# A change to a kernel

A Trainium2 kernel in raw Bass. Each change is traced through the code before it is run; then its result is given, and at the end why.

## The inputs

From the reference program:

~~~python
kernel_name = 'mk_gps_d2_gnn_r16_e8c618'
~~~

The reference program's inputs, by name, type and shape:

~~~text
x: float32 [3125, 256]
src: int32 [100000]
dst: int32 [100000]
edge_type_64: int32 [100000]
edge_weight: float32 [100000]
edge_weight_n2: float32 [100000]
L0_gnn_query_emb: float32 [256]
L0_gnn_Wq: float32 [256, 256]
L0_gnn_bq: float32 [256]
L0_gnn_Wk: float32 [256, 256]
L0_gnn_bk: float32 [256]
L0_gnn_Wv: float32 [256, 256]
L0_gnn_bv: float32 [256]
L0_gnn_rel_w: float32 [64, 64]
L0_gnn_Wo: float32 [256, 256]
L0_gnn_bo: float32 [256]
L0_gnn_gamma: float32 [256]
L0_gnn_beta: float32 [256]
L0_mix_Wq: float32 [4, 256, 256]
L0_mix_Wk: float32 [4, 256, 256]
L0_mix_Wv: float32 [4, 256, 256]
L0_mix_Wo: float32 [4, 256, 256]
L0_mix_bo: float32 [4, 256]
L0_mix_ln1_g: float32 [4, 256]
L0_mix_ln1_b: float32 [4, 256]
L0_mix_W1: float32 [4, 256, 1024]
L0_mix_b1: float32 [4, 1024]
L0_mix_W2: float32 [4, 1024, 256]
L0_mix_b2: float32 [4, 256]
L0_mix_ln2_g: float32 [4, 256]
L0_mix_ln2_b: float32 [4, 256]
L0_ffn_gate_w: float32 [256, 16]
L0_ffn_gate_b: float32 [16]
L0_ffn_w1: float32 [16, 256, 512]
L0_ffn_w2: float32 [16, 256, 512]
L0_ffn_w3: float32 [16, 512, 256]
L1_gnn_gamma: float32 [256]
L1_gnn_beta: float32 [256]
L1_gnn_W_in: float32 [256, 256]
L1_gnn_b_in: float32 [256]
L1_gnn_W_out: float32 [256, 256]
L1_gnn_b_out: float32 [256]
L1_gnn_W_x2i: float32 [512, 512]
L1_gnn_b_x2i: float32 [512]
L1_gnn_W_h2h: float32 [256, 512]
L1_mix_Wqkv: float32 [1536, 256]
L1_mix_Wout: float32 [256, 512]
L1_mix_bout: float32 [256]
L1_ffn_attention_mask: float32 [8, 1, 1, 256]
L1_ffn_wr: float32 [256, 1]
L1_ffn_br: float32 [1]
L1_ffn_w1: float32 [256, 1024]
L1_ffn_b1: float32 [1024]
L1_ffn_w2: float32 [1024, 256]
L1_ffn_b2: float32 [256]
~~~

## The kernel

This version passes the check below. Parts that the changes do not touch are left out, as marked.

~~~python
import struct
import concourse.bass as bass
from concourse import mybir
from contextlib import ExitStack
F32 = mybir.dt.float32
BF16 = mybir.dt.bfloat16
I32 = mybir.dt.int32
ALU = mybir.AluOpType
ACT = mybir.ActivationFunctionType
AX = mybir.AxisListType
ds = bass.ds
N = 3125
D = 256
P = 128
NT = -(-N // P)
# ... lines 16 to 18 left out
EP = 125
EC = E // EP
LAYERS = 4
# ... lines 22 to 32 stand in the diff
RB = 240
SR = RB // 2
MT = 8
# ... lines 36 to 40 left out
HEADS, HD, NREL = 4, 64, 64
NX, HX, PICK = 16, 512, 2
XT = (PICK * N + NX * (P - 1)) // P
BIG = 1e30
EPS = 1e-5
def need(eng, sem, value):
    if not isinstance(value, int) or value > 0:
        eng.wait_ge(sem, value)
# ... lines 49 to 57 left out
def at(t):
    return ds(t, 1)
# ... lines 60 to 65 left out
        sb = lambda name, shape, dt=F32: k.sb(c, "l_" + name, shape, dt)
# ... lines 67 to 69 left out
        self.W = sb("W", [P, 2, 2 * LI])
# ... lines 71 to 77 left out
        self.bd = sb("bd", [P, P])
# ... lines 79 to 186 left out
        for ch in range(2):
# ... lines 188 to 190 left out
class Kernel:
# ... lines 192 to 195 left out
    def sb(self, ctx, name, shape, dt=F32):
        return ctx.enter_context(self.nc.sbuf_tensor(name, shape, dt))
    def pb(self, ctx, name, shape, dt=F32):
        return ctx.enter_context(self.nc.psum_tensor(name, shape, dt))
# ... lines 200 to 218 left out
        self.identf = identf = self.sb(c, "identf", [P, P])
# ... lines 220 to 223 left out
        self.eps = eps = self.sb(c, "eps", [P, 1])
# ... lines 225 to 247 left out
    def finish_stats(self, dve, st, mean, var, n):
        dve.tensor_tensor(mean, st[:, 0:n, 1], st[:, 0:n, 4], ALU.subtract)
        dve.tensor_tensor(var, st[:, 0:n, 2], st[:, 0:n, 5], ALU.add)
        dve.drain()
        dve.tensor_tensor(mean, mean, mean, ALU.mult)
        dve.tensor_scalar(var, var, 1.0 / D, None, ALU.mult)
        dve.drain()
        dve.scalar_tensor_tensor(out=var, in0=mean, scalar=0.25, in1=var, op0=ALU.mult, op1=ALU.add)
        dve.drain()
        dve.tensor_tensor(mean, st[:, 0:n, 1], st[:, 0:n, 4], ALU.add)
        dve.drain()
        return dve.tensor_scalar(mean, mean, 0.5, None, ALU.mult)
# ... lines 260 to 267 left out
    def norm_x(self):
        nc, a, XN, RES = self.nc, self.a, self.XN, self.RES
        z_tail, s_in, s_st, s_sd, s_xn = (self.sem(f"x_{x}") for x in ("z", "in", "st", "sd", "xn"))
        with ExitStack() as c:
            X = self.sb(c, "x_X", [P, NT, D])
            st = self.sb(c, "x_stats", [P, NT, 6])
# ... lines 274 to 300 left out
    def prepare_edges(self):
# ... lines 302 to 307 left out
        K, SG, SP = self.KEYS, self.SG, self.SP
        with ExitStack() as c:
# ... lines 310 to 312 left out
            DI, SI, TI = sb("di", [P, SW], I32), sb("si", [P, SW], I32), sb("ti", [P, SW], I32)
# ... lines 314 to 323 left out
            with nc.Block() as block:
# ... lines 325 to 352 left out
                def _(dve):
# ... lines 354 to 367 left out
                    dve.tensor_copy(self.REC[:, :, 6:], CPI[:, 0:1].bitcast(F32).unsqueeze(1).to_broadcast([EP, EC, 2]))
                    dve.tensor_copy(ior[:, :, :], self.iota_t[0:EP, 0:P].unsqueeze(2).to_broadcast([EP, P, HC]))
# ... lines 370 to 376 stand in the diff
                    dve.tensor_scalar(live(YI), live(DI), P - 1, None, ALU.bitwise_and)
                    dve.drain()
# ... lines 379 to 384 left out
                    for b in range(EC // HC):
# ... lines 386 to 388 left out
                        dve.tensor_tensor(oht[:, b % 2, :, :], dt[:, cols].unsqueeze(1).to_broadcast([EP, NT, HC]), ior[:, 0:NT, :], ALU.is_equal).then_inc(s_oh, 1)
# ... lines 390 to 429 left out
                    more = lambda j: K[:, 0, EC + j * NT * ROW:EC + (j + 1) * NT * ROW].rearrange("p (t j) -> p t j", j=ROW)
# ... lines 431 to 436 left out
                def _(act):
                    for h in range(2):
                        act.wait_ge(s_ct, h + 1)
                        whole = min(4, EC // P - 4 * h)
                        cells = lambda x: x.rearrange("p (q n) -> p q n", n=P)[:, 0:whole, 0:EP]
# ... lines 442 to 564 left out
    def order_rows(self):
# ... lines 566 to 569 left out
        VB, DLC, NDR, blk = self.VB, self.DLC, self.NDR, self.blk
        with ExitStack() as c:
            sb = lambda name, shape, dt=F32: self.sb(c, "k_" + name, shape, dt)
            DI, SI, TI, YI = (sb(x, [P, SW], I32) for x in ("di", "si", "ti", "yi"))
# ... lines 574 to 578 left out
            with nc.Block() as block:
# ... lines 580 to 594 left out
                def _(dve):
# ... lines 596 to 604 left out
                    first = DI[:, :].rearrange("p (r j) -> p r j", j=ROW)[:, :, 0]
# ... lines 606 to 635 left out
    def place_pairs(self, pool, count):
        for _ in range(count):
            if self.placed < EC:
                i = self.placed
                half = 0 if i < ALONE else i % 2
                if i == 0:
                    pool.wait_ge(self.s_zero[0], 16 * FILL)
                if i == ALONE + 1 - ALONE % 2:
                    pool.wait_ge(self.s_zero[1], 16 * FILL)
                need(pool, self.s_sc[half], 16 * self.landed[half])
                pool.indirect_dma_start(self.pairs[half], bass.IndirectOffsetOnAxis(self.FARC[:, i:i + 1].bitcast(I32), 0),
                                        self.REC[:, i, 0:4].bitcast(F32), None, compute_op=ALU.add).then_inc(self.s_sc[half], 16)
                self.placed += 1
                self.landed[half] += 1
# ... lines 650 to 658 left out
    def project(self):
        nc, a, XN = self.nc, self.a, self.XN
# ... lines 661 to 665 left out
        with ExitStack() as c:
            W, bias, q01 = self.pW, self.pbias, self.q01
# ... lines 668 to 673 left out
            with nc.Block() as block:
                @block.sync
                def _(sp):
# ... lines 677 to 680 left out
                            sp.dma_start(self.kv_tab[ds(t * P, P), :].rearrange("p (j d) -> p j d", j=2), kv[:, r % 2, :, :]).then_inc(s_out[r % 2], 16)
                    steps(sp, NT, NU, 1, step)
                    sp.wait_ge(s_out[0], 16 * (NT - NT // 2))
# ... lines 684 to 690 stand in the diff
                    dve.drain()
                    dve.sem_inc(s_q, 1)
                    def step(i, u):
                        on, t, r = tile(i, u, 2, NU, NT)
                        if on:
# ... lines 696 to 700 left out
                            dve.tensor_tensor(qf[:, 0, :], pqk[b][:, 0:D], bias[:, 0, :], ALU.add).then_inc(s_vq, 1)
# ... lines 702 to 741 left out
    def att_rows(self, keep):
# ... lines 743 to 745 left out
        s_set, s_rel, s_oh, s_q, s_k, s_sc, s_d, s_ex, s_va, s_vw, s_a, s_ev = (n(f"a_{x}") for x in (
# ... lines 747 to 752 left out
        with ExitStack() as c:
# ... lines 754 to 768 left out
            with nc.Block() as block:
                @block.sync
                def _(sp):
                    sp.dma_start(relf[:, :], a["L0_gnn_rel_w"]).then_inc(s_rel, 16)
                    def step(i, u):
                        on, t, r = tile(i, u, 0, UB, RB)
                        if on and r % HB2 == 0:
                            h = r // HB2
                            need(sp, s_oh, i * AHEAD + (h - AHEAD + 1))
                            sp.dma_start(dlb[:, h, :, :], self.dl_tab[ds(t * P, HB2 * P)].partition_broadcast(P)).then_inc(s_bc[h], 16)
                            sp.dma_start(tyb[:, h, :, :], self.ty_tab[ds(t * (ROW * P), HB2 * ROW * P)].partition_broadcast(NREL)).then_inc(s_bc[h], 16)
# ... lines 780 to 783 left out
                    steps(sp, RB, UB, 10, step)
                    for r in range(AU):
                        sp.wait_ge(s_out[r], 16 * (RB // AU))
                @block.gpsimd
                def _(pool):
# ... lines 789 to 795 stand in the diff
                            pool.wait_ge(s_clr, t + 1)
                        for j in range(ROW):
# ... lines 798 to 863 left out
                def _(pe):
# ... lines 865 to 867 left out
                    def step(i, u):
# ... lines 869 to 884 left out
                        if on:
                            pe.wait_ge(s_va, t + 1)
                            pe.wait_ge(s_vw, t + 1)
                            need(pe, s_ev, t - (NA - 1))
                            for e in range(ROW):
# ... lines 890 to 895 stand in the diff
        n = self.sem
        s_nd, s_ed, s_nb, s_mt, s_me, s_run, s_rt, s_rc, s_init, s_top, s_bt, s_dx, s_w = (n(f"n_{x}") for x in (
            "nd", "ed", "nb", "mt", "me", "run", "rt", "rc", "init", "top", "bt", "dx", "w"))
        s_oh, s_sc, s_pv, s_acc = (n(f"n_{x}") for x in ("oh", "sc", "pv", "acc"))
# ... lines 900 to 951 stand in the diff
                    dve.tensor_tensor(PEN[:, 0, 0:1], NDR[:, 0:1], pe2[:, 0:1], ALU.not_equal)
                    dve.tensor_tensor(PEN[:, 1, NR - 1:], NDR[:, NR - 1:], pe2[:, 1:2], ALU.not_equal)
                    dve.drain()
                    dve.tensor_scalar(PEN[:, :, :], PEN[:, :, :], -BIG, None, ALU.mult)
                    for f in range(2):
                        dve.wait_ge(s_mt, f + 1)
                        dve.tensor_copy(MT[0:SR, :, f * P:(f + 1) * P], pt[f][0:SR, :].rearrange("p (h r) -> p h r", h=HEADS))
                    dve.drain()
# ... lines 960 to 978 stand in the diff
                    for s in range(2):
                        for h in range(HEADS):
                            dve.tensor_tensor_scan(SCN[:, s, h, dirs[s]], PEN[:, s, dirs[s]], MT[:, h, dirs[s]], init[:, s * 4 + h:s * 4 + h + 1], ALU.add, ALU.max)
                    dve.drain()
                    dve.tensor_tensor(MT[:, :, :], SCN[:, 0, :, :], SCN[:, 1, :, :], ALU.max).then_inc(s_top, 1)
                    for f in range(2):
                        dve.wait_ge(s_bt, f + 1)
# ... lines 986 to 991 stand in the diff
                    def step(i, u):
                        if u % UB == 0:
                            at_blk[0] = self.load_blocks(dve, regs, i * 2 + u // UB, 2)
                        on, t, r = tile(i, u, 0, 2 * UB, RB)
# ... lines 996 to 998 left out
                        on, t, r = tile(i, u, 2, 2 * UB, RB)
                        if on:
                            k = at_blk[0][u % UB]
# ... lines 1002 to 1017 stand in the diff
                    for f in range(2):
# ... lines 1019 to 1039 stand in the diff
                        if on:
                            pe.wait_ge(s_oh, t + 1)
# ... lines 1042 to 1048 stand in the diff
        parts = ACC[:, :, :].rearrange("p t (h d) -> p t h d", h=HEADS)
        total = parts[:, :, :, HD:].squeeze(3)
        n = self.sem
        s_x, s_xr, s_in, s_row, s_tr, s_tt, s_mm, s_g, s_st, s_sd = (n(f"o_{x}") for x in ("x", "xr", "in", "row", "tr", "tt", "mm", "g", "st", "sd"))
        with ExitStack() as c:
            sb = lambda name, shape, dt=F32: self.sb(c, "o_" + name, shape, dt)
            pb = lambda name, shape, dt=F32: self.pb(c, "o_" + name, shape, dt)
            X, VS = sb("X", [P, NT, D]), sb("VS", [P, NT, D])
            W, vec = sb("W", [P, 2, D]), sb("vec", [P, 3, D])
            none, rden = sb("none", [P, NT, HEADS]), sb("rden", [P, NT, HEADS])
            row, alt, rowT = sb("rows", [P, 2, D]), sb("alt", [P, D]), sb("rowT", [P, 2, 2, P])
            st, mean, rstd = sb("stats", [P, NT, 6]), sb("mean", [P, NT]), sb("rstd", [P, NT])
# ... lines 1061 to 1166 left out
    def load_back(self, eng, layer):
        w = lambda x: self.a["L0_mix_" + x][at(layer), :].squeeze(0)
        for first, size, x in ((4, 2, "ln2_g"), (6, 2, "ln2_b"), (8, 8, "b1")):
            eng.dma_start(self.cols[:, first:first + size], w(x).rearrange("(c p) -> p c", p=P)).then_inc(self.s_back, 16)
        for j, x in enumerate(("bo", "b2")):
            eng.dma_start(self.brow[:, j, :], w(x).partition_broadcast(P)).then_inc(self.s_back, 16)
        eng.dma_start(self.Wo[:, :, :], self.a["L0_mix_Wo"][at(layer), :, :].squeeze(0).rearrange("(c p) f -> p c f", p=P)).then_inc(self.s_back, 16)
    def mix0(self):
        nc, a, H = self.nc, self.a, self.RES
        MH, MD, FF, FC, GT = 8, 32, 1024, 8, 5
        SCALE = MD ** -0.25
        NG, GH = NT // GT, GT * P // 2
        n = self.sem
        names = ("wf", "st", "sd", "row", "tr", "tt", "mm", "qk", "v", "cm", "cmt", "dg", "cmb", "kd", "ek", "cx", "cn", "ct", "ctt", "m", "ms",
                 "qd", "qe", "qr", "qtr", "qt", "y", "h", "st2", "sd2", "frow", "ftr", "ftt", "u", "gel", "fy", "fh",
                 "c0", "c1", "dE", "dP", "dV")
        S = {x: n("m_" + x) for x in names}
        S0 = dict(zip(("pc0", "pc1", "pwf"), self.soft_sems("m_first", 3)))
        s = lambda x: S0[x] if x in S0 else S[x]
# ... lines 1186 to 1192 stand in the diff
            QK = sb("QK", [P, NT, 2 * D])
            VX = sb("VX", [P, NT, 2, P + 1])
            CM, cmT, dg, CMB = sb("CM", [P, D]), sb("cmT", [P, 2]), sb("dg", [P, 2, P]), sb("CMB", [P, D])
# ... lines 1196 to 1199 left out
            flat = VX[:, :, :, :].rearrange("p t c n -> p (t c n)")
# ... lines 1201 to 1204 left out
            frow = QK[:, 15:18, :].rearrange("p t c -> p (t c)")[:, 0:GT * D].rearrange("p (j d) -> p j d", j=GT)
# ... lines 1206 to 1211 left out
            edges = lambda layer, t: ds((layer * NT + t) * MT, MT)
# ... lines 1213 to 1217 left out
            for layer in range(LAYERS):
                def load_ffn(eng, done):
                    eng.dma_start(W1, a["L0_mix_W1"][at(layer), :, :].squeeze(0).rearrange("(c p) f -> p c f", p=P)).then_inc(s(done), 16)
                    eng.dma_start(W2, a["L0_mix_W2"][at(layer), :, :].squeeze(0).rearrange("(c p) f -> p c f", p=P)).then_inc(s(done), 16)
# ... lines 1222 to 1225 left out
                with nc.Block() as block:
# ... lines 1227 to 1240 left out
                    def _(sp):
                        if layer == 0:
                            self.fill(sp, EARLY, 2 * FILL)
                            sp.wait_ge(s("cx"), NT)
                        else:
                            def step(i, u):
                                on, t, r = tile(i, u, 0, NU, NT)
                                if on:
                                    if isinstance(t, int) and t == 2:
                                        self.load_back(sp, layer)
# ... lines 1251 to 1258 stand in the diff
                    @block.vector
                    def _(dve):
                        self.finish_stats(dve, st, mean[:, :], rstd[:, :], NT).then_inc(s("st"), 1)
                        dve.memset(CM[:, :], -BIG)
# ... lines 1263 to 1266 left out
                        def step(i, u):
                            on, t, r = tile(i, u, 0, NU, NT)
                            if on:
                                need(dve, s("tr"), t - 1)
                                dve.tensor_scalar(row[:, r % 2, :], H[:, at(t), :], mean[:, at(t)], rstd[:, at(t)],
                                                  ALU.subtract, ALU.mult).then_inc(s("row"), 1)
                                dve.wait_ge(s(f"{'' if layer else 'p'}c{r % 2}"), 16 * uses(i, u, 0, NU, 2) + 16)
# ... lines 1274 to 1318 left out
                        def step(i, u):
# ... lines 1320 to 1332 left out
                            if on0:
                                dve.tensor_tensor(mh(QD[:, b0, :]), mh(QK[:, at(t0), 0:D].squeeze(1)), qm[:, b0, :].unsqueeze(2).to_broadcast([P, MH, MD]), ALU.subtract).then_inc(s("qd"), 1)
                            dve.drain()
                            if on:
                                dve.tensor_tensor(mh(QE[:, b, :]), mh(QE[:, b, :]), qs[:, b, :].unsqueeze(2).to_broadcast([P, MH, MD]), ALU.mult).then_inc(s("qr"), 1)
                            on, t, r = tile(i, u, 3, NU, NT)
                            if on:
                                dve.wait_ge(s("y"), t + 1)
                                dve.tensor_tensor(H[:, at(t), :], H[:, at(t), :], py[r % 2], ALU.add).then_inc(s("h"), 1)
# ... lines 1342 to 1347 stand in the diff
                        dve.reciprocal(rstd[:, :], rstd[:, :])
                        dve.drain()
                        def rows(g):
                            for j in range(GT):
                                t = g * GT + j
                                need(dve, s("ftr"), t - GT + 1)
                                dve.tensor_scalar(frow[:, j, :], H[:, t, :], mean[:, t:t + 1], rstd[:, t:t + 1], ALU.subtract, ALU.mult).then_inc(s("frow"), 1)
                            dve.drain()
                            these = H[:, g * GT:(g + 1) * GT, :]
# ... lines 1357 to 1359 left out
                        for g in range(NG + 1):
                            for j in range(GT if g else 0):
                                t = (g - 1) * GT + j
                                dve.wait_ge(s("fy"), t + 1)
                                dve.tensor_tensor(H[:, t, :], H[:, t, :], py[j % 2], ALU.add).then_inc(s("fh"), 1)
# ... lines 1365 to 1373 left out
                    def _(act):
# ... lines 1375 to 1391 left out
                        def step(i, u):
                            on, t, r = tile(i, u, 0, NU, NT)
                            if on:
                                act.wait_ge(s("kd"), t + 1)
                                need(act, s("cx"), t - 1)
                                act.activation(EK[:, r % 2, :], KD[:, r % 2, :], ACT.Exp, scale=SCALE).then_inc(s("ek"), 1)
                        steps(act, NT, NU, 0, step)
                        def step(i, u):
                            on, t, r = tile(i, u, 0, NU, NT)
                            if on:
                                act.wait_ge(s("qd"), t + 1)
                                need(act, s("qtr"), t - 1)
                                act.activation(QE[:, r % 2, :], QD[:, r % 2, :], ACT.Exp, scale=SCALE).then_inc(s("qe"), 1)
                            on, t, r = tile(i, u, 2, NU, NT)
                            if on:
                                act.wait_ge(s("qtr"), t + 1)
# ... lines 1408 to 1413 stand in the diff
                        for g in range(NG):
                            need(act, s("u"), g * (2 * FC))
                            for j in range(GT):
                                t = g * GT + j
                                act.wait_ge(s("ftr"), t + 1)
                                for ch in range(2):
                                    last = act.activation(hT[:, ch, j * P:(j + 1) * P], pt[j % 2][:, ch, :], ACT.Identity, scale=g2[:, ch:ch + 1], bias=b2[:, ch:ch + 1])
                                last.then_inc(s("ftt"), 1)
                            sort(1, GT - 1 if g else 0)
                            need(act, s("fy"), g * GT)
                            for x in range(2 * FC):
                                act.wait_ge(s("u"), g * (2 * FC) + x + 1)
                                act.activation(G[:, x // 2, x % 2 * GH:(x % 2 + 1) * GH], ub(g, x), ACT.Gelu, bias=bf[:, x // 2:x // 2 + 1]).then_inc(s("gel"), 1)
# ... lines 1427 to 1429 left out
                    def _(pe):
# ... lines 1431 to 1463 left out
                        def step(i, u):
                            on, t, r = tile(i, u, 0, NU, NT)
                            if on:
                                pe.wait_ge(s("ek"), t + 1)
                                first, final = isinstance(t, int) and t == 0, isinstance(t, int) and t == NT - 1
# ... lines 1469 to 1483 left out
                        def step(i, u):
                            on, t, r = tile(i, u, 1, NU, NT)
                            if on:
# ... lines 1487 to 1490 left out
                                pe.transpose(pt[b][:, 1, :], QE[:, b, P:], self.identf[:, :]).then_inc(s("qtr"), 1)
                            on, t, r = tile(i, u, 2, NU, NT)
                            if on:
                                b = r % 2
                                pe.wait_ge(s("qt"), t + 1)
                                need(pe, s("h"), t - 1)
                                for ch in range(2):
# ... lines 1498 to 1503 stand in the diff
                        for g in range(NG + 1):
                            for j in range(GT if g < NG else 0):
                                t = g * GT + j
                                pe.wait_ge(s("frow"), t + 1)
                                need(pe, s("ftt"), t - 1 if j else t)
                                pe.transpose(pt[j % 2][:, 0, :], frow[:, j, 0:P], self.identf[:, :])
                                pe.transpose(pt[j % 2][:, 1, :], frow[:, j, P:], self.identf[:, :]).then_inc(s("ftr"), 1)
                            need(pe, s("gel"), g * (2 * FC))
                            for j in range(GT if g else 0):
# ... lines 1513 to 1516 left out
                                last.then_inc(s("fy"), 1)
# ... lines 1518 to 1542 left out
        act.activation(rstd, rstd, ACT.Sqrt, bias=self.eps[:, :]).then_inc(s_sd, 1)
    def route(self, ctx, xs_tab):
        nc, a, XN = self.nc, self.a, self.XN
# ... lines 1546 to 1549 left out
        s_in, s_st, s_sd, s_xn, s_tr, s_tt, s_mm, s_lg, s_d, s_e, s_oh, s_pf, s_z, s_slot, s_turn = (n(f"r_{x}") for x in (
            "in", "st", "sd", "xn", "tr", "tt", "mm", "lg", "d", "e", "oh", "pf", "z", "slot", "turn"))
        s_sc = self.soft_sems("r_sc", NU)
        with ExitStack() as c:
# ... lines 1554 to 1570 left out
            with nc.Block() as block:
# ... lines 1572 to 1664 left out
                def _(pe):
                    pe.wait_ge(s_in, 32)
                    def step(i, u):
                        on, t, r = tile(i, u, 0, NU, NT)
                        if on:
                            b = r % 2
                            pe.wait_ge(s_xn, t + 1)
                            need(pe, s_tt, t - 1)
                            pe.transpose(pt[b][:, 0, :], XN[:, t, 0:P], self.identf[:, :])
                            pe.transpose(pt[b][:, 1, :], XN[:, t, P:], self.identf[:, :]).then_inc(s_tr, 1)
# ... lines 1675 to 1682 left out
                    steps(pe, NT, NU, 1, step)
                    pe.wait_ge(s_oh, 1)
                    pe.matmul(ppf[:, :, :], self.lower[:, :], OH[:, :, :], start=True, stop=True)
# ... lines 1686 to 1692 stand in the diff
                        on, t, r = tile(i, u, 0, NU, NT)
                        if on:
                            rows = TAIL if isinstance(t, int) and t == NT - 1 else P
                            need(pool, s_sc[r], i * 32)
                            for j in range(2):
                                pool.sem_inc(s_turn, 1)
                                pool.indirect_dma_start(xs_tab, bass.IndirectOffsetOnAxis(SLOT[0:rows, t, j:j + 1], 0), XN[0:rows, t, :], None).then_inc(s_sc[r], 16)
                    steps(pool, NT, NU, 0, step)
                    self.place_pairs(pool, 2)
                    for r in range(NU):
                        pool.wait_ge(s_sc[r], 32 * ((NT + NU - 1 - r) // NU))
    def experts(self, xs_tab, ys_tab):
# ... lines 1705 to 1707 left out
        s_x, s_w, s_w3 = [n(f"e_x{i}") for i in range(4)], [n(f"e_w{i}") for i in range(4)], [n(f"e_w3{i}") for i in range(4)]
# ... lines 1709 to 1821 left out
    def combine(self, ys_tab):
        nc, RES, SLOT, GATE = self.nc, self.RES, self.SLOT, self.GATE
# ... lines 1824 to 1853 left out
    def batch_norm(self, HB, FIO):
        nc, a, XN = self.nc, self.a, self.XN
        n = self.sem
        s_in, s_st, s_rt, s_xn, s_sum, s_cen, s_sqr, s_sq, s_var, s_sd, s_row, s_tr, s_tt, s_mm, s_f = (n(f"b_{x}") for x in (
            "in", "st", "rt", "xn", "sum", "cen", "sqr", "sq", "var", "sd", "row", "tr", "tt", "mm", "f"))
        s_park = n("b_park")
        with ExitStack() as c:
            sb = lambda name, shape, dt=F32: self.sb(c, "b_" + name, shape, dt)
            pb = lambda name, shape, dt=F32: self.pb(c, "b_" + name, shape, dt)
            W, vec, bias = sb("W", [P, 2, 2 * D]), sb("vec", [P, 2, D]), sb("bias", [P, 2, D])
# ... lines 1864 to 1960 left out
        nc, RES = self.nc, self.RES
# ... lines 1962 to 1966 left out
        NG = -(-NT // 2)
# ... lines 1968 to 2075 left out
        nc, a, XN, RES = self.nc, self.a, self.XN, self.RES
        n = self.sem
        s_w, s_hb, s_res, s_ta, s_tb, s_ea, s_eb, s_mx, s_mm, s_gt, s_dn = (n(f"g_{x}") for x in ("w", "hb", "res", "ta", "tb", "ea", "eb", "mx", "mm", "gt", "dn"))
# ... lines 2079 to 2082 left out
            W, b_row, bo = sb("W", [P, 6, 2 * D]), sb("b_row", [1, 2 * D]), sb("bo", [1, D])
# ... lines 2084 to 2172 left out
    def last_ffn(self, w_tab, out):
        nc, a, XN, RES = self.nc, self.a, self.XN, self.RES
        FF, FC, GT = 1024, 8, 5
        NG, GH = NT // GT, GT * P // 2
        KEEP = max(1, N // 2) - 1
        n = self.sem
        s_nst, s_nsd, s_xn = (n(f"f_{x}") for x in ("nst", "nsd", "xn"))
        s_in, s_tr, s_tt, s_u, s_gel, s_y, s_yr, s_res, s_out = (n(f"f_{x}") for x in ("in", "tr", "tt", "u", "gel", "y", "yr", "res", "out"))
        s_wr, s_w, s_st, s_ld, s_gm, s_gt, s_g1, s_gb, s_cd, s_pf = (n(f"k_{x}") for x in ("wr", "w", "st", "ld", "gm", "gt", "g1", "gb", "cd", "pf"))
        with ExitStack() as c:
            sb = lambda name, shape, dt=F32: self.sb(c, "f_" + name, shape, dt)
            pb = lambda name, shape, dt=F32: self.pb(c, "f_" + name, shape, dt)
            W1, W2, bf, brow = sb("W1", [P, 2, FF]), sb("W2", [P, FC, D]), sb("bf", [P, FC]), sb("brow", [1, D])
# ... lines 2186 to 2190 left out
            ROW, HIT = sb("ROW", [P, NT * P]), sb("HIT", [P, NT * P])
# ... lines 2192 to 2335 left out
    def run(self, out):
# ... lines 2337 to 2340 left out
        self.xn_tab = self.dram("xn_tab", [NP, D])
        self.res_tab, self.hb_tab = self.dram("res_tab", [NP, D]), self.dram("hb_tab", [NP, D])
        self.stage(self.constants)
        self.XN = self.sb(self.ctx, "XN", [P, NT, D])
        self.RES, self.rst = self.sb(self.ctx, "RES", [P, NT, D]), self.sb(self.ctx, "rst", [P, NT, 6])
# ... lines 2346 to 2350 left out
        self.s_sc, self.placed, self.landed = self.soft_sems("q_sc", 2), 0, [0, 0]
        self.s_zero = self.soft_sems("q_zero", 2)
        self.s_cx, self.s_flip, self.s_tk, self.s_ka = self.soft_sems("q_turn", 4)
        with ExitStack() as rows:
# ... lines 2355 to 2357 left out
            self.DLC, self.NDR = self.sb(rows, "DLC", [P, RB]), self.sb(rows, "NDR", [P, SW // ROW])
            self.blk, self.pcol = self.sb(rows, "blk", [1, RB + 2 * UB], I32), self.sb(rows, "pcol", [P, 1])
            with ExitStack() as cells:
                self.CELL, self.FARF, self.C2 = self.sb(cells, "CELL", [EP, EC]), self.sb(cells, "FARF", [EP, EC]), self.sb(cells, "C2", [EP, 1])
# ... lines 2362 to 2368 stand in the diff
                self.stage(self.mix0)
            with ExitStack() as att:
# ... lines 2371 to 2412 left out
~~~

## The check

Each version is built for the chip and then run in the instruction-level simulator with its race detector on. The run must end, and the outputs must be finite and agree with the reference within bounds. A version can fail by a data race, a semaphore race, a deadlock, NaN or inf, wrong values, a read of memory that it has not written, or a refusal by the build. The simulator fills memory that was never written with NaN and refuses most reads of bytes that still belong to an earlier tile.

## Change 1, to the kernel above

~~~diff
--- before.py
+++ after.py
@@ -22,11 +22,12 @@
 SW = 1024
 ROW = 4
 UB = 8
-BESIDE = (20, 147, 145, 146)
+BESIDE = (20, 147, 145, 62)
 ALONE = 20
+NODES = 170
 NZ = 500
 FILL = 16
-EARLY = 8
+EARLY = 6
 TOP, LOW = SW.bit_length() - 1, P.bit_length() - 1
 SORTING = (0, 1, 2)
 SLOTS = (0, 2, 4, 6, 8, 10, 12, 14, 15)
@@ -370,7 +371,7 @@
                     for x in (NKI, PKI):
                         dve.tensor_scalar(x[:, :], x[:, :], 18, BARE, ALU.logical_shift_left, ALU.bitwise_or)
                     with dve.Fori(0, NT) as t:
-                        dve.bn_stats(self.st[:, at(t), :], self.RES[:, at(t), :])
+                        dve.bn_stats(self.rst[:, at(t), :], self.RES[:, at(t), :])
                     dve.wait_ge(s_in, 48)
                     live = lambda x: x[0:EP, 0:EC]
                     dve.scalar_tensor_tensor(out=CF[:, :], in0=live(SI), scalar=float(NP), in1=live(DI), op0=ALU.mult, op1=ALU.add).then_inc(s_cf, 1)
@@ -684,7 +685,7 @@
                     sp.wait_ge(s_out[1], 16 * (NT // 2))
                 @block.gpsimd
                 def _(pool):
-                    self.place_pairs(pool, 40)
+                    self.place_pairs(pool, 46)
                 @block.vector
                 def _(dve):
                     dve.tensor_scalar(q01[:, :], q01[:, :], 0.1, None, ALU.mult)
@@ -789,7 +790,7 @@
                     for t in range(RB):
                         need(pool, s_va, t - (UB - 1))
                         need(pool, s_vw, t - (UB - 1))
-                        if t % 6 == 5:
+                        if t % 16 == 15:
                             self.place_pairs(pool, 1)
                         if t < OWN:
                             pool.memset(KV[t], 0.0).then_inc(s_clr, 1)
@@ -890,6 +891,82 @@
                                 last = pe.matmul(sums[t % NA], self.identf[:, :], VW[:, t % NV, e, :, :], start=e == 0, stop=e == ROW - 1)
                             last.then_inc(s_a, 1)
                     steps(pe, RB, UB, 3, step)
+    def tail_rows(self, dve, g, j):
+        t = g * self.GT + j
+        need(dve, self.s_ftr, t - self.GT + 1)
+        dve.tensor_scalar(self.frow[:, j, :], self.RES[:, t, :], self.fmean[:, t:t + 1], self.frstd[:, t:t + 1], ALU.subtract, ALU.mult).then_inc(self.s_frow, 1)
+    def tail_bias(self, dve, g):
+        these = self.RES[:, g * self.GT:(g + 1) * self.GT, :]
+        dve.tensor_tensor(these, these, self.fbrow.unsqueeze(1).to_broadcast([P, self.GT, D]), ALU.add)
+        dve.drain()
+    def tail_add(self, dve, t):
+        dve.wait_ge(self.s_fy, t + 1)
+        dve.tensor_tensor(self.RES[:, t, :], self.RES[:, t, :], self.fy[t % self.GT % 2], ALU.add).then_inc(self.s_fh, 1)
+    def tail_on_dve(self, dve):
+        GT, NG = self.GT, NT // self.GT
+        for g in range(NG + 1):
+            for j in range(GT if g < NG else 0):
+                yield
+            for j in range(GT if g else 0):
+                if j:
+                    self.tail_add(dve, (g - 1) * GT + j - 1)
+                yield
+                yield
+            if g:
+                self.tail_add(dve, g * GT - 1)
+            for x in range(2 * self.FC if g < NG else 0):
+                if g + 1 < NG:
+                    if 2 <= x < 2 + GT:
+                        self.tail_rows(dve, g + 1, x - 2)
+                    if x == 2 + GT:
+                        dve.drain()
+                        self.tail_bias(dve, g + 1)
+                yield
+    def tail_on_act(self, act):
+        GT, NG, GH = self.GT, NT // self.GT, self.GT * P // 2
+        for g in range(NG):
+            need(act, self.s_u, g * (2 * self.FC))
+            for j in range(GT):
+                act.wait_ge(self.s_ftr, g * GT + j + 1)
+                for ch in range(2):
+                    last = act.activation(self.fhT[:, ch, j * P:(j + 1) * P], self.fpt[j % 2][:, ch, :], ACT.Identity, scale=self.fcols[:, ch:ch + 1], bias=self.fcols[:, 2 + ch:3 + ch])
+                last.then_inc(self.s_ftt, 1)
+                yield
+            need(act, self.s_fy, g * GT)
+            for x in range(2 * self.FC):
+                act.wait_ge(self.s_u, g * (2 * self.FC) + x + 1)
+                act.activation(self.fG[:, x // 2, x % 2 * GH:(x % 2 + 1) * GH], self.fu[x % 2], ACT.Gelu, bias=self.fcols[:, 4 + x // 2:5 + x // 2]).then_inc(self.s_gel, 1)
+                yield
+    def tail_on_pe(self, pe):
+        GT, NG, GH, FC = self.GT, NT // self.GT, self.GT * P // 2, self.FC
+        pe.wait_ge(self.s_wf, 16 * 6)
+        for g in range(NG + 1):
+            for j in range(GT if g < NG else 0):
+                t = g * GT + j
+                pe.wait_ge(self.s_frow, t + 1)
+                need(pe, self.s_ftt, t - 1 if j else t)
+                pe.transpose(self.fpt[j % 2][:, 0, :], self.frow[:, j, 0:P], self.identf[:, :])
+                pe.transpose(self.fpt[j % 2][:, 1, :], self.frow[:, j, P:], self.identf[:, :]).then_inc(self.s_ftr, 1)
+                yield
+            need(pe, self.s_gel, g * (2 * FC))
+            for j in range(GT if g else 0):
+                t = (g - 1) * GT + j
+                need(pe, self.s_fh, t - 1 if j else t)
+                for f in range(FC):
+                    last = pe.matmul(self.fy[j % 2], self.fG[:, f, j * P:(j + 1) * P], self.fW2[:, f, :], start=f == 0, stop=f == FC - 1)
+                    if f == FC // 2 - 1:
+                        yield
+                last.then_inc(self.s_fy, 1)
+                yield
+            if g < NG:
+                pe.wait_ge(self.s_ftt, (g + 1) * GT)
+                for x in range(2 * FC):
+                    need(pe, self.s_gel, g * (2 * FC) + x - 1)
+                    for ch in range(2):
+                        last = pe.matmul(self.fu[x % 2], self.fW1[:, ch, x // 2 * P:(x // 2 + 1) * P], self.fhT[:, ch, x % 2 * GH:(x % 2 + 1) * GH],
+                                         start=ch == 0, stop=ch == 1)
+                    last.then_inc(self.s_u, 1)
+                    yield
     def att_nodes(self):
         nc = self.nc
         MROW, ACC, NDR = self.MROW, self.ACC, self.NDR
@@ -900,52 +977,73 @@
         s_xn = n("n_xn")
         s_ld = [n(f"n_ld{i}") for i in range(2)]
         HW = HEADS * (HD + 1)
-        NR = SW // ROW
+        NR, PACE, LEAD = SW // ROW, 58, 4
         with ExitStack() as c:
             sb = lambda name, shape, dt=F32: self.sb(c, "n_" + name, shape, dt)
             AR, oh = sb("AR", [P, 2, UB, HW]), sb("oh", [P, UB, P])
             MT, SCN = sb("MT", [P, HEADS, NR]), sb("SCN", [P, 2, HEADS, NR])
-            PEN, ends = sb("PEN", [P, 2, NR]), sb("ends", [P, 10])
-            edge, cin, run = sb("edge", [1, 2, P]), sb("cin", [1, 10, P]), sb("run", [1, 8, P + 2])
+            PEN, ends = sb("PEN", [P, 2, NR]), sb("ends", [P, 4, HEADS])
+            edge, cin, run = sb("edge", [1, 2, P]), sb("cin", [HEADS, 4, P]), sb("run", [HEADS, 2, P + 2])
             init = sb("init", [P, 8])
             W = sb("W", [P, RB, HEADS])
             pt = [self.pb(c, f"n_pt{b}", [P, 512]) for b in range(2)]
             pe2 = self.pb(c, "n_pe", [P, 512])
-            prow = self.pb(c, "n_prow", [1, 2048])
+            edges = self.pb(c, "n_prow", [P, 512])
+            prow = edges[0:HEADS, :]
+            self.FC, self.GT = 8, 5
+            GH = self.GT * P // 2
+            self.fmean, self.frstd = sb("fmean", [P, NT]), sb("frstd", [P, NT])
+            flat = self.XN[:, :, :].rearrange("p t d -> p (t d)")
+            self.fW1, self.fW2 = flat[:, 0:2048].rearrange("p (c f) -> p c f", c=2), flat[:, 2048:4096].rearrange("p (c f) -> p c f", c=self.FC)
+            self.fhT = flat[:, 4096:5376].rearrange("p (c n) -> p c n", c=2)
+            self.fbrow, self.fcols = flat[:, 5376:5632], flat[:, 5632:5644]
+            self.fG, self.frow = sb("fG", [P, self.FC, self.GT * P]), sb("frow", [P, self.GT, D])
+            self.fpt = [self.pb(c, f"n_fpt{b}", [P, 512])[:, 0:D].rearrange("p (c n) -> p c n", c=2) for b in range(2)]
+            self.fy = [pe2[:, 0:D], edges[:, 0:D]]
+            self.fu = [self.pb(c, f"n_fu{b}", [P, 512])[:, 0:GH] for b in range(2)]
+            self.s_wf, self.s_frow, self.s_ftr, self.s_ftt, self.s_u, self.s_gel, self.s_fy, self.s_fh, s_fst, s_fsd = (n(f"n_{x}") for x in (
+                "wf", "frow", "ftr", "ftt", "u", "gel", "fy", "fh", "fst", "fsd"))
+            BEGUN = (5, 9, 12, 15, 26)
+            more = lambda t: (t + 1) * PACE // 100 - t * PACE // 100
             pv = [pt[0][:, 0:HW], pt[1][:, 0:HW]]
             dirs = (slice(None), slice(None, None, -1))
             with nc.Block() as block:
                 @block.sync
                 def _(sp):
-                    sp.dma_start(self.XN[:, :, :], self.xn_tab.rearrange("(t p) d -> p t d", p=P)).then_inc(s_xn, 16)
+                    w = lambda x: self.a["L0_mix_" + x][at(LAYERS - 1), :].squeeze(0)
+                    for first, size, x in ((0, 2, "ln2_g"), (2, 2, "ln2_b"), (4, 8, "b1")):
+                        sp.dma_start(self.fcols[:, first:first + size], w(x).rearrange("(c p) -> p c", p=P)).then_inc(self.s_wf, 16)
+                    sp.dma_start(self.fbrow, w("b2").partition_broadcast(P)).then_inc(self.s_wf, 16)
+                    sp.dma_start(self.fW1, self.a["L0_mix_W1"][at(LAYERS - 1), :, :].squeeze(0).rearrange("(c p) f -> p c f", p=P)).then_inc(self.s_wf, 16)
+                    sp.dma_start(self.fW2, self.a["L0_mix_W2"][at(LAYERS - 1), :, :].squeeze(0).rearrange("(c p) f -> p c f", p=P)).then_inc(self.s_wf, 16)
                     def step(i, u):
                         on, t, r = tile(i, u, 0, 2 * UB, RB)
                         if on and r % UB == 0:
                             need(sp, s_pv, t - UB)
                             sp.dma_start(AR[:, r // UB, :, :], self.row_tab[ds(t * P, UB * P), :].rearrange("(t p) d -> p t d", p=P)).then_inc(s_ld[r // UB], 16)
                     steps(sp, RB, 2 * UB, 0, step)
+                    sp.wait_ge(self.s_fy, NT)
+                    sp.dma_start(self.XN[:, :, :], self.xn_tab.rearrange("(t p) d -> p t d", p=P)).then_inc(s_xn, 16)
                     sp.wait_ge(s_xn, 16)
                 @block.gpsimd
                 def _(pool):
-                    self.place_pairs(pool, 25)
-                    pool.wait_ge(s_w, 1)
-                    for t in range(RB):
-                        if t % 6 == 0:
-                            self.place_pairs(pool, 1)
-                        if t % UB == 0:
-                            pool.wait_ge(s_ld[t // UB % 2], t // (2 * UB) * 16 + 16)
-                        x = AR[:, t // UB % 2, t % UB, :].rearrange("p (h d) -> p h d", h=HEADS)
-                        pool.tensor_tensor(x, x, W[:, t, :].unsqueeze(2).to_broadcast([P, HEADS, HD + 1]), ALU.mult).then_inc(s_sc, 1)
+                    self.place_pairs(pool, NODES)
                 @block.vector
                 def _(dve):
+                    tail = self.tail_on_dve(dve)
+                    self.finish_stats(dve, self.rst, self.fmean[:, :], self.frstd[:, :], NT).then_inc(s_fst, 1)
                     dve.memset(ACC[:, :, :], 0.0)
                     dve.memset(MT[:, :, :], LEAST)
                     dve.memset(edge[:, :, :], -1.0)
                     dve.memset(run[:, :, :], -BIG)
-                    dve.drain()
+                    dve.wait_ge(s_fsd, 1)
+                    dve.reciprocal(self.frstd[:, :], self.frstd[:, :])
+                    dve.drain()
+                    for j in range(self.GT):
+                        self.tail_rows(dve, 0, j)
                     dve.wait_ge(s_ed, 1)
-                    dve.tensor_copy(edge[:, 0, 1:], prow[:, 0:P - 1])
-                    dve.tensor_copy(edge[:, 1, 0:P - 1], prow[:, P + 1:2 * P]).then_inc(s_nb, 1)
+                    dve.tensor_copy(edge[:, 0, 1:], prow[0:1, 0:P - 1])
+                    dve.tensor_copy(edge[:, 1, 0:P - 1], prow[0:1, P + 1:2 * P]).then_inc(s_nb, 1)
                     dve.tensor_tensor(PEN[:, 0, 1:], NDR[:, 1:], NDR[:, 0:NR - 1], ALU.not_equal)
                     dve.tensor_tensor(PEN[:, 1, 0:NR - 1], NDR[:, 1:], NDR[:, 0:NR - 1], ALU.not_equal)
                     dve.wait_ge(s_nd, 1)
@@ -960,19 +1058,23 @@
                     for s in range(2):
                         for h in range(HEADS):
                             dve.tensor_tensor_scan(SCN[:, s, h, dirs[s]], PEN[:, s, dirs[s]], MT[:, h, dirs[s]], -BIG, ALU.add, ALU.max)
-                        dve.tensor_reduce(ends[:, 8 + s:9 + s], PEN[:, s, :], AX.X, ALU.min)
-                    dve.drain()
-                    dve.tensor_copy(ends[:, 0:4], SCN[:, 0, :, NR - 1])
-                    dve.tensor_copy(ends[:, 4:8], SCN[:, 1, :, 0])
+                        dve.tensor_reduce(ends[:, 2 + s, 0:1], PEN[:, s, :], AX.X, ALU.min)
+                    dve.drain()
+                    dve.tensor_copy(ends[:, 0, :], SCN[:, 0, :, NR - 1])
+                    dve.tensor_copy(ends[:, 1, :], SCN[:, 1, :, 0])
+                    dve.tensor_copy(ends[:, 2:4, 1:], ends[:, 2:4, 0:1].to_broadcast([P, 2, HEADS - 1]))
                     dve.drain()
                     dve.sem_inc(s_run, 1)
+                    dve.wait_ge(self.s_wf, 16 * 6)
+                    self.tail_bias(dve, 0)
                     dve.wait_ge(s_rt, 1)
-                    dve.tensor_copy(cin[:, :, :], prow[:, 0:10 * P].rearrange("o (j n) -> o j n", j=10))
+                    dve.tensor_copy(cin[:, :, :], prow[:, :].rearrange("h (j n) -> h j n", j=4))
                     dve.drain()
                     for s in range(2):
-                        for h in range(HEADS):
-                            last = dve.tensor_tensor_scan(run[:, s * 4 + h, 1:P + 1][:, dirs[s]], cin[:, 8 + s, dirs[s]], cin[:, s * 4 + h, dirs[s]], -BIG, ALU.add, ALU.max)
+                        last = dve.tensor_tensor_scan(run[:, s, 1:P + 1][:, dirs[s]], cin[:, 2 + s, dirs[s]], cin[:, s, dirs[s]], -BIG, ALU.add, ALU.max)
                     last.then_inc(s_rc, 1)
+                    for _ in range(BEGUN[3]):
+                        next(tail, None)
                     dve.wait_ge(s_init, 1)
                     dve.tensor_copy(init[:, :], pe2[:, 2:10])
                     dve.drain()
@@ -986,6 +1088,8 @@
                         view = lambda x: x[:, :, :].rearrange("r (p f) h -> r f h p", f=2)[:, f, :, :]
                         last = dve.tensor_tensor(view(W), view(MROW), pt[f][:, :].rearrange("r (h p) -> r h p", h=HEADS)[:, :, 0:SR], ALU.subtract)
                     last.then_inc(s_dx, 1)
+                    for _ in range(BEGUN[4] - BEGUN[3]):
+                        next(tail, None)
                     dve.wait_ge(s_w, 1)
                     regs = [dve.alloc_register(f"n_blk{j}") for j in range(UB)]
                     at_blk = [None]
@@ -1002,16 +1106,46 @@
                             dve.wait_ge(s_pv, t + 1)
                             need(dve, s_acc, t)
                             dve.tensor_tensor(ACC[:, at(k), :], ACC[:, at(k), :], pv[r % 2], ALU.add).then_inc(s_acc, 1)
+                            for _ in range(more(t)):
+                                next(tail, None)
                     steps(dve, RB, 2 * UB, 2, step)
+                    for _ in tail:
+                        pass
                 @block.scalar
                 def _(act):
+                    act.wait_ge(s_fst, 1)
+                    act.activation(self.frstd[:, :], self.frstd[:, :], ACT.Sqrt, bias=self.eps[:, :]).then_inc(s_fsd, 1)
+                    act.wait_ge(self.s_wf, 16 * 6)
+                    tail = self.tail_on_act(act)
+                    for _ in range(BEGUN[3]):
+                        next(tail)
                     act.wait_ge(s_dx, 1)
                     act.activation(W[:, :, :], W[:, :, :], ACT.Exp).then_inc(s_w, 1)
+                    act.wait_ge(s_w, 1)
+                    for _ in range(BEGUN[4] - BEGUN[3]):
+                        next(tail)
+                    for t in range(RB + LEAD):
+                        if t < RB:
+                            c = t // UB
+                            if t % UB == 0:
+                                act.wait_ge(s_ld[c % 2], c // 2 * 16 + 16)
+                            for h in range(HEADS):
+                                x = AR[:, c % 2, t % UB, h * (HD + 1):(h + 1) * (HD + 1)]
+                                last = act.activation(x, x, ACT.Copy, scale=W[:, t, h:h + 1])
+                            last.then_inc(s_sc, 1)
+                        for _ in range(more(t - LEAD) if t >= LEAD else 0):
+                            next(tail, None)
+                    for _ in tail:
+                        pass
                 @block.tensor
                 def _(pe):
                     ident = self.identf
-                    pe.transpose(prow[:, 0:P], NDR[:, NR - 1:], ident[:, :])
-                    pe.transpose(prow[:, P:2 * P], NDR[:, 0:1], ident[:, :]).then_inc(s_ed, 1)
+                    tail = self.tail_on_pe(pe)
+                    def begin(k):
+                        for _ in range(BEGUN[k] - (BEGUN[k - 1] if k else 0)):
+                            next(tail)
+                    pe.transpose(prow[0:1, 0:P], NDR[:, NR - 1:], ident[:, :])
+                    pe.transpose(prow[0:1, P:2 * P], NDR[:, 0:1], ident[:, :]).then_inc(s_ed, 1)
                     pe.wait_ge(s_nb, 1)
                     pe.transpose(pe2[:, 0:1], edge[:, 0, :], ident[0:1, 0:1])
                     pe.transpose(pe2[:, 1:2], edge[:, 1, :], ident[0:1, 0:1]).then_inc(s_nd, 1)
@@ -1019,21 +1153,24 @@
                         for h in range(HEADS):
                             last = pe.transpose(pt[f][0:SR, h * P:(h + 1) * P], MROW[:, :, :].rearrange("r (p f) h -> r f h p", f=2)[:, f, h, :], ident[:, :])
                         last.then_inc(s_mt, 1)
+                    begin(0)
+                    begin(1)
                     pe.wait_ge(s_run, 1)
-                    for j in range(10):
-                        last = pe.transpose(prow[:, j * P:(j + 1) * P], ends[:, j:j + 1], ident[:, :])
+                    for j in range(4):
+                        last = pe.transpose(prow[:, j * P:(j + 1) * P], ends[:, j, :], ident[:, :])
                     last.then_inc(s_rt, 1)
+                    begin(2)
                     pe.wait_ge(s_rc, 1)
                     for s in range(2):
-                        for h in range(HEADS):
-                            j = s * 4 + h
-                            last = pe.transpose(pe2[:, 2 + j:3 + j], run[:, j, 2 * s:2 * s + P], ident[0:1, 0:1])
+                        last = pe.transpose(pe2[:, 2 + s * HEADS:2 + (s + 1) * HEADS], run[:, s, 2 * s:2 * s + P], ident[0:HEADS, 0:HEADS])
                     last.then_inc(s_init, 1)
+                    begin(3)
                     pe.wait_ge(s_top, 1)
                     for f in range(2):
                         for h in range(HEADS):
                             last = pe.transpose(pt[f][:, h * P:(h + 1) * P], MT[:, h, f * P:(f + 1) * P], ident[:, :])
                         last.then_inc(s_bt, 1)
+                    begin(4)
                     pe.wait_ge(s_dx, 1)
                     def step(i, u):
                         on, t, r = tile(i, u, 1, 2 * UB, RB)
@@ -1042,7 +1179,11 @@
                             pe.wait_ge(s_sc, t + 1)
                             need(pe, s_acc, t - 1)
                             pe.matmul(pv[r % 2], oh[:, r % UB, :], AR[:, r // UB, r % UB, :], start=True, stop=True).then_inc(s_pv, 1)
+                            for _ in range(more(t)):
+                                next(tail, None)
                     steps(pe, RB, 2 * UB, 1, step)
+                    for _ in tail:
+                        pass
     def att_out(self):
         nc, a = self.nc, self.a
         ACC, XN, RES = self.ACC, self.XN, self.RES
@@ -1186,7 +1327,7 @@
         with ExitStack() as c:
             sb = lambda name, shape, dt=F32: self.sb(c, "m_" + name, shape, dt)
             pb = lambda name, shape, dt=F32: self.pb(c, "m_" + name, shape, dt)
-            Wqkv, Wo, brow, st, bd = self.Wqkv, self.Wo, self.brow, self.st, self.bd
+            Wqkv, Wo, brow, st, bd = self.Wqkv, self.Wo, self.brow, self.rst, self.bd
             g1, b1, g2, b2, bf = (self.cols[:, x:x + k] for x, k in ((0, 2), (2, 2), (4, 2), (6, 2), (8, FC)))
             mean, rstd = sb("mean", [P, NT]), sb("rstd", [P, NT])
             row, rowT = sb("rows", [P, 2, D]), sb("rowT", [P, 2, 2, P])
@@ -1251,8 +1392,9 @@
                                     need(sp, s("dE"), t - 1)
                                     sp.dma_start(crow[:, r % 2, :, :], self.cell_tab[edges(layer, t), :].partition_broadcast(EP)).then_inc(s(f"c{r % 2}"), 16)
                             steps(sp, NT, NU, 0, step)
-                            sp.wait_ge(s("cx"), NT)
-                            load_ffn(sp, "wf")
+                            if layer < LAYERS - 1:
+                                sp.wait_ge(s("cx"), NT)
+                                load_ffn(sp, "wf")
                         if layer + 1 < LAYERS:
                             self.load_front(sp, layer + 1)
                     FRONT, BACK = 16 * 5 * (layer + 1), 16 * 6 * (layer + 1)
@@ -1342,6 +1484,8 @@
                                 dve.drain()
                                 dve.bn_stats(st[:, at(t), :], H[:, at(t), :])
                         steps(dve, NT, NU, 3, step)
+                        if layer == LAYERS - 1:
+                            return
                         dve.drain()
                         self.finish_stats(dve, st, mean[:, :], rstd[:, :], NT).then_inc(s("st2"), 1)
                         dve.wait_ge(s("sd2"), 1)
@@ -1408,6 +1552,8 @@
                                 need(act, s("y"), t - 1)
                                 act.activation(rowT[:, r % 2, :, :], pt[r % 2], ACT.Copy).then_inc(s("qt"), 1)
                         steps(act, NT, NU, 2, step)
+                        if layer == LAYERS - 1:
+                            return
                         act.wait_ge(s("st2"), 1)
                         act.activation(rstd[:, :], rstd[:, :], ACT.Sqrt, bias=self.eps[:, :]).then_inc(s("sd2"), 1)
                         act.wait_ge(self.s_back, BACK)
@@ -1498,6 +1644,8 @@
                                     last = pe.matmul(py[b], rowT[:, b, ch, :], M[:, ch, :], start=ch == 0, stop=ch == 1)
                                 last.then_inc(s("y"), 1)
                         steps(pe, NT, NU, 2, step)
+                        if layer == LAYERS - 1:
+                            return
                         pe.wait_ge(s("h"), NT)
                         pe.wait_ge(s("qt"), NT)
                         pe.wait_ge(s("wf" if layer else "pwf"), 32)
@@ -1686,7 +1834,7 @@
                     pe.matmul(ptot[:, :, :], self.ones[:, :], OH[:, :, :], start=True, stop=True).then_inc(s_pf, 1)
                 @block.gpsimd
                 def _(pool):
-                    self.place_pairs(pool, 23)
+                    self.place_pairs(pool, 18)
                     pool.wait_ge(s_slot, 1)
                     pool.wait_ge(s_z, 1 + 16 * (XT // 8))
                     def step(i, u):
@@ -2362,7 +2510,7 @@
                 self.ZERO = self.sb(cells, "ZERO", [P, NZ])
                 self.Wqkv, self.Wo = self.sb(cells, "Wqkv", [P, 2, 3 * D]), self.sb(cells, "Wo", [P, 2, D])
                 self.cols, self.brow = self.sb(cells, "cols", [P, 16]), self.sb(cells, "brow", [P, 2, D])
-                self.st, self.bd = self.sb(cells, "stats", [P, NT, 6]), self.sb(cells, "bd", [P, P])
+                self.bd = self.sb(cells, "bd", [P, P])
                 self.s_front, self.s_back = self.soft_sems("m_load", 2)
                 self.SG, self.SP = self.sb(cells, "SG", [P, LOW]), self.sb(cells, "SP", [P, LOW])
                 self.stage(self.prepare_edges)
~~~

### Trace

1. The diff, hunk by hunk.
   - Constants: `BESIDE[3]` 146→62, `NODES = 170`, `EARLY` 8→6.
   - `prepare_edges`: `bn_stats` writes `self.rst`, not `self.st`.
   - `project`: 40→46 `place_pairs`. `att_rows`: one pair per 16 tiles, not per 6.
   - New generators `tail_rows`, `tail_bias`, `tail_add`, `tail_on_dve`, `tail_on_act`, `tail_on_pe`: the last layer's feed-forward, moved into `att_nodes`.
   - `att_nodes` setup: `ends` [P,4,4], `cin` and `run` on 4 partitions, `prow` one bank, new PSUM `n_fpt0/1`, `n_fu0/1`, views of `XN`, ten semaphores, `BEGUN`, `PACE`, `LEAD`.
   - `att_nodes` queues: sync loads weights into `XN` views and reloads `XN` after `s_fy`; the AR scaling moves from gpsimd to scalar; DVE, ACT and PE advance their generators.
   - `mix0`: `st` is `self.rst`; the last layer returns before its feed-forward and skips `load_ffn`.
   - `route`: 23→18 pairs. `run`: `self.st` removed.

2. Moved statistics. `self.rst` is allocated in `run` as [P, NT, 6], the shape that `self.st` had. `prepare_edges` writes it, and `mix0` reads it through `st`. In the last layer `dve.bn_stats(st[:, at(t), :], H[:, at(t), :])` still precedes the `return`, so `finish_stats(dve, self.rst, ...)` in `att_nodes` has written input, provided nothing in between reuses `rst`; those lines are left out.

3. PSUM count. `pt` 2, `pe2` 1, `edges` 1, `fpt` 2, `fu` 2: eight banks of 2 KiB, exactly the partition's 16 KiB. Each `fy` and `fpt` view is 256 fp32 and each `fu` view 320, within one bank. Could `fy[0] = pe2[:, 0:D]` overwrite `pe2[:, 2:10]` before its copy to `init`? The first `fy` matmul lies after 26 PE yields, in the main loop past `pe.wait_ge(s_dx, 1)`, and DVE increments `s_dx` after that copy and a drain. No overlap follows.

4. The end scans. `pe.transpose(prow[:, j*P:(j+1)*P], ends[:, j, :], ident)` turns [128,4] into [4,128]; four of them fill 512 columns. `cin` becomes [4,4,128], rows 2 and 3 holding the penalty repeated for the four heads by `ends[:, 2:4, 1:]`, after a drain. The scan then runs one head per partition. The transposes back put [128,4] at `pe2` columns 2+4s, the s*4+h order that `init` uses. Shapes and order agree.

5. Scalar scaling. `act.activation(x, x, ACT.Copy, scale=W[:, t, h:h+1])` takes a [P,1] pointer scale, which the Trainium skill allows. `W` is guarded by `act.wait_ge(s_w, 1)`, AR by `s_ld`, and AR reuse by `need(sp, s_pv, t - UB)`.

6. Start of the generators, counted in yields.
   - PE, g=0: 5 transposes give yields 1-5; 16 `fu` products give 6-21. g=1: 5 transposes give 22-26. `BEGUN[4]` = 26 stops there.
   - ACT, g=0: 5 copies give 1-5, 16 Gelus give 6-21; g=1: 5 copies give 22-26.
   - DVE: 5, then 16, then 5, also 26.
   Does the prologue lock? ACT stops at 15 with `s_gel` = 10 and waits `s_dx`. PE `begin(3)` ends at x=9, needing `s_gel` 8. PE then issues `s_bt`, so DVE reaches `s_dx`, ACT goes on to Gelu x=15, and PE's x=15 needing `s_gel` 14 is met. DVE's rows for g=1 fall at x=2..6, inside its first 15. The prologue finishes on all three engines.

7. After 26 the lists part. PE in g=1 now has, per output tile, a yield at `f == FC // 2 - 1` and one after `last.then_inc(self.s_fy, 1)`: yields 27-36 for five tiles. Only 37 issues the first `fu` product, `s_u` = 17. DVE likewise has two `yield`s per tile. ACT has none there: after the copies comes `need(act, self.s_fy, g * GT)` at once. ACT's 27th `next` therefore emits waits for `s_fy >= 5` and `s_u >= 17`, which PE meets at its 36th and 37th item.

8. Does `LEAD` = 4 absorb these ten items? `more(t)` = (t+1)*58//100 - t*58//100. t=0: 0; t=1: 1; t=2: 0 (174//100 = 1); t=3: 1 (232//100 = 2); t=4: 0; t=5: 1 (348//100 = 3). ACT at loop t=4 calls more(0)=0. At t=5 it scales row tile 5, raising `s_sc` to 6, then calls more(1)=1: item 27. The ACT queue is strict FIFO, so scaling tile 6 stands behind `s_fy >= 5`.

9. PE at that point. It performs matmuls t=0..5, each behind `pe.wait_ge(s_sc, t + 1)`, with 0+1+0+1+0+1 = 3 tail items: 27, 28, 29. Item 28 finishes the first output tile, so `s_fy` = 1; item 29 is half of the second. Matmul t=6 then waits for `s_sc >= 7`, which only ACT's tile 6 raises.

10. Could something else release either side? `s_fy` is incremented only in `tail_on_pe`, `s_sc` only in ACT's loop; gpsimd now holds only `self.place_pairs(pool, NODES)`. PE does not skip ahead: the reorder window pulls only weight loads forward, and the stuck item is a wait in its stream. DVE may finish tile 0's add, but it feeds neither semaphore. ACT waits for PE's items 30-37, PE waits for ACT's tile 6: a closed cycle, independent of timing.

11. Correction check on step 8: `more` on PE uses t from `tile(i, u, 1, ...)`, the tile just multiplied, the same numbering as ACT's `t - LEAD`. The body of `steps` is left out; `range(more(t))` needs a Python int there, so unrolled tiles are presumed. A register t would instead stop the build.

12. Remaining places. The `XN` reload waits `s_fy >= NT`, after the last matmuls read `fW2`, hence after the other views were used. The last layer's early `return` on PE removes its wait on `wf`, and sync's `if layer < LAYERS - 1` removes its `load_ffn`. The pair totals rest on left-out `E`.

13. Weighing. The cycle in steps 7-10 arises on every schedule at row tile 6 of 240. The forecast is a hang between the scalar and tensor queues; the unseen `steps` body leaves a small chance of a build refusal.

Verdict before the run: it deadlocks (chance of passing: 5 in 100).

### Result

The version deadlocked.

~~~text
DeadlockException: Deadlock detected!
simulate(): machine quiescent with 5 timeline(s) still parked — deadlock:
  Core 0: ACT waits for PE, PE waits for ACT.
  The program has branches, so an instruction said to be still to come may never run.
  Core 0: ACT is stuck at I-44046 (EventSemaphore, just before kernel.py:938): n_fy (Sem249) is 1 and must be >= 5. PE I-45351 (Matmult, kernel.py:956) would add 1, but comes 5 instructions after I-45346, where PE is stuck; 23 more instructions would add to it.
  Core 0: PE is stuck at I-45346 (EventSemaphore, just before kernel.py:1181): n_sc (Sem237) is 6 and must be >= 7. ACT I-44051 (Activation, kernel.py:1134) would add 1, but comes 5 instructions after I-44046, where ACT is stuck; 233 more instructions would add to it.
  Core 0: PL is stuck at I-46765 (EventSemaphore, just before kernel.py:215): barrier_Pool_Activation_PE_DVE_SP_gather (Sem96) is 0 and must be >= 4. SP I-46762 (Drain, just after kernel.py:1026) would add 1, but comes 30 instructions after I-39867, where SP is stuck; 71 more instructions would add to it.
  Core 0: DVE is stuck at I-40802 (EventSemaphore, just before kernel.py:1108): n_pv (Sem238) is 6 and must be >= 7. PE I-45347 (Matmult, kernel.py:1181) would add 1, but comes 1 instruction after I-45346, where PE is stuck; 233 more instructions would add to it.
  Core 0: SP is stuck at I-39867 (DMACopy, kernel.py:1023): n_pv (Sem238) is 6 and must be >= 8. PE I-45347 (Matmult, kernel.py:1181) would add 1, but comes 1 instruction after I-45346, where PE is stuck; 233 more instructions would add to it.
~~~

## Trying a fix

Steps 7 to 10 found this: ACT waits at `n_fy` 1 for 5, and PE at `n_sc` 6 for 7. `tail_on_act` lacks the ten `yield`s per group that PE and DVE give output tiles. A repair must supply those, placed before the `s_fy` wait.

~~~diff
--- before.py
+++ after.py
@@ -932,4 +932,6 @@
                     last = act.activation(self.fhT[:, ch, j * P:(j + 1) * P], self.fpt[j % 2][:, ch, :], ACT.Identity, scale=self.fcols[:, ch:ch + 1], bias=self.fcols[:, 2 + ch:3 + ch])
                 last.then_inc(self.s_ftt, 1)
+                yield
+            for _ in range(2 * GT if g else 0):
                 yield
             need(act, self.s_fy, g * GT)
~~~

ACT's item 37 now waits for PE's items 36 and 37, four tiles behind PE's numbering, and likewise in each group. The first 26 items are unchanged. ACT has 21 + 4 * 31 = 145 items and PE 155, below the 26 + 139 that the loops allow. PE waits only for earlier ACT items. Remaining risks are faults the hang hid: a race over the `XN` views or `rst`, or a pair count that rests on left-out lines. Chance of passing: 80 in 100.

The patched version passed the check.

The run confirms that the patched version ends and passes in the simulator; it was not run on a chip. The patch cures the fault: ACT's wait for `s_fy >= 5` moves from its item 27 to its item 37, by which PE's numbering has reached the increments of items 36 and 37, and no wait is added or loosened. The word "must" in the try is too strong: any order in which ACT scales the tiles that PE needs before ACT waits for `s_fy` would break the cycle. It gives up no part of the change; the feed-forward still runs beside the attention. The pass does not show that the version ends for other values of `PACE`.

## Why change 1 failed

A wait placed in one in-order queue must not stand in front of an increment that the other queue needs before it can supply the awaited count. The rule comes from the code and the message: each queue holds the increment that the other awaits. The Trainium skill lists unsatisfiable semaphore waits as a cause of hangs and makes ScalarE strict FIFO, so a chip would hang too; not run.

Before the change, gpsimd scaled `AR`, and the last feed-forward ran inside `mix0`, so in `att_nodes` no feed-forward wait stood before an `s_sc` increment in the queue that made it.

The trace in hindsight. The verdict before the run was right, and steps 7 to 10 decided it. One wording in step 1 is false: `tail_rows`, `tail_bias` and `tail_add` contain no `yield`, so they are plain methods and only the three `tail_on_` functions are generators; the count of items does not change. Step 11 presumed what the left-out body of `steps` does; the run of the failing version shows that no refusal by the build came first. Step 2's reservation about uses of `rst` in between, and step 12's about the pair totals, rest on left-out lines; the patched version's pass answers them for the simulator.

To carry over. When work is interleaved on several engine queues by generators stepped at a shared pace, count the yields per group on each queue and compare where each wait lands with where its increment lands. A fixed lead covers only a lag no longer than itself, with both counted in the same unit: here `LEAD` counts tiles, and the lag of ten counts items, of which there are 58 per 100 tiles.
